# Hand-synchronised five-engine wavelet mix: windowed analysis, per-channel scaling, projection and synthesis over four resident input slots

A Trainium2 kernel in raw Bass, reviewed for correctness before it was run.

## The reference

~~~python
import numpy as np
import jax
import jax.numpy as jnp
def _softmax(x, axis=-1):
    return jax.nn.softmax(x, axis=axis)
def _gelu(x):
    return jax.nn.gelu(x, approximate=True)
def _silu(x):
    return jax.nn.silu(x)
def _sigmoid(x):
    return jax.nn.sigmoid(x)
def _layernorm(x, axis=-1, eps=1e-5):
    m = jnp.mean(x, axis=axis, keepdims=True)
    v = jnp.var(x, axis=axis, keepdims=True)
    return (x - m) / jnp.sqrt(v + eps)
def _scatter_add(tgt, idx, src, axis=0):
    return tgt.at[idx].add(src)
def _segment_sum(src, seg, n):
    return jax.ops.segment_sum(src, seg, n)
kernel_name = 'mk_conv_seq_d1_conv_nhwc64_3f3014'
def setup_inputs(seed: int = 0):
    np.random.seed(seed)
    _w = jnp.asarray
    def _rec_inputs():
        import jax
        import jax.numpy as jnp
        _gk = jax.random.key(seed)
        x = -8.161e-05 + 0.9999 * jax.random.normal(jax.random.fold_in(_gk, 1), (8, 512, 207, 64), jnp.float32)
        return x
    x = _rec_inputs()
    def _L0_conv_setup():
        import jax, jax.numpy as jnp
        import numpy as np
        from jax import lax
        _DEC_LO = np.array([-0.010597401784997278, 0.032883011666982945, 0.030841381835986965, -0.18703481171888114, -0.02798376941698385, 0.6308807679295904, 0.7148465705525415, 0.23037781330885523], dtype=np.float32)
        _DEC_HI = np.array([-0.23037781330885523, 0.7148465705525415, -0.6308807679295904, -0.02798376941698385, 0.18703481171888114, 0.030841381835986965, -0.032883011666982945, -0.010597401784997278], dtype=np.float32)
        _L = 8
        _LEVEL = 3
        _ANA_K = jnp.asarray(np.stack([_DEC_LO[::-1].copy(), _DEC_HI[::-1].copy()]))[:, None, :]
        _SYN_K = jnp.asarray(np.stack([_DEC_LO, _DEC_HI]))[None, :, :]
        def _dwt(sig):
            out = lax.conv_general_dilated(sig[:, None, :], _ANA_K, (2,), [(_L - 2, _L - 1)], dimension_numbers=('NCH', 'OIH', 'NCH'))
            return (out[:, 0], out[:, 1])
        def _idwt(ca, cd):
            lhs = jnp.stack([ca, cd], axis=1)
            out = lax.conv_general_dilated(lhs, _SYN_K, (1,), [(1, 1)], lhs_dilation=(2,), dimension_numbers=('NCH', 'OIH', 'NCH'))
            return out[:, 0]
        key = jax.random.key(seed)
        ks = jax.random.split(key, 4)
        B, T, N, D = (8, 512, 207, 64)
        x = jax.random.normal(ks[0], (B, T, N, D), dtype=jnp.float32)
        component_weights = jax.random.normal(ks[1], (_LEVEL + 1, 1, 1, D, 1), dtype=jnp.float32) * 0.2
        proj_w = jax.random.normal(ks[2], (D, D), dtype=jnp.float32) * (1.0 / np.sqrt(D).astype(np.float32))
        proj_b = jax.random.normal(ks[3], (D,), dtype=jnp.float32) * 0.01
        return {'x': x, 'component_weights': component_weights, 'proj_w': proj_w, 'proj_b': proj_b}
    _L0_conv_all = _L0_conv_setup()
    _L0_conv_in = {k: v for k, v in _L0_conv_all.items() if k in ('component_weights', 'proj_w', 'proj_b', )}
    del _L0_conv_all
    return {
        "x": x,
        "L0_conv_component_weights": _L0_conv_in["component_weights"],
        "L0_conv_proj_w": _L0_conv_in["proj_w"],
        "L0_conv_proj_b": _L0_conv_in["proj_b"],
    }
def reference(x, L0_conv_component_weights, L0_conv_proj_w, L0_conv_proj_b):
    import jax
    import jax.numpy as jnp
    def _L0_conv_ref(x, component_weights, proj_w, proj_b):
        import jax, jax.numpy as jnp
        import numpy as np
        from jax import lax
        _DEC_LO = np.array([-0.010597401784997278, 0.032883011666982945, 0.030841381835986965, -0.18703481171888114, -0.02798376941698385, 0.6308807679295904, 0.7148465705525415, 0.23037781330885523], dtype=np.float32)
        _DEC_HI = np.array([-0.23037781330885523, 0.7148465705525415, -0.6308807679295904, -0.02798376941698385, 0.18703481171888114, 0.030841381835986965, -0.032883011666982945, -0.010597401784997278], dtype=np.float32)
        _L = 8
        _LEVEL = 3
        _ANA_K = jnp.asarray(np.stack([_DEC_LO[::-1].copy(), _DEC_HI[::-1].copy()]))[:, None, :]
        _SYN_K = jnp.asarray(np.stack([_DEC_LO, _DEC_HI]))[None, :, :]
        def _dwt(sig):
            out = lax.conv_general_dilated(sig[:, None, :], _ANA_K, (2,), [(_L - 2, _L - 1)], dimension_numbers=('NCH', 'OIH', 'NCH'))
            return (out[:, 0], out[:, 1])
        def _idwt(ca, cd):
            lhs = jnp.stack([ca, cd], axis=1)
            out = lax.conv_general_dilated(lhs, _SYN_K, (1,), [(1, 1)], lhs_dilation=(2,), dimension_numbers=('NCH', 'OIH', 'NCH'))
            return out[:, 0]
        B, T, N, D = x.shape
        sig = x.transpose(0, 2, 3, 1).reshape(-1, T)
        a = sig
        details = []
        for _ in range(_LEVEL):
            a, d = _dwt(a)
            details.append(d)
        coeffs = [a] + details[::-1]
        w = component_weights.reshape(_LEVEL + 1, D)
        enh = []
        for i, c in enumerate(coeffs):
            m = c.shape[-1]
            enh.append((c.reshape(-1, D, m) * w[i][None, :, None]).reshape(-1, m))
        rec = enh[0]
        for d in enh[1:]:
            rec = _idwt(rec[:, :d.shape[-1]], d)
        Tr = rec.shape[-1]
        if Tr > T:
            rec = rec[:, :T]
        elif Tr < T:
            rec = jnp.pad(rec, ((0, 0), (0, T - Tr)))
        xr = rec.reshape(B, N, D, T).transpose(0, 3, 1, 2)
        return x + xr @ proj_w.T + proj_b
    def _gn(v, G=32, eps=1e-5):
        B_, H_, W_, C_ = v.shape
        g = v.reshape(B_, H_, W_, G, C_ // G)
        m = jnp.mean(g, axis=(1, 2, 4), keepdims=True)
        s = jnp.var(g, axis=(1, 2, 4), keepdims=True)
        return ((g - m) / jnp.sqrt(s + eps)).reshape(v.shape)
    def _ln_c(v, eps=1e-6):
        m = jnp.mean(v, axis=-1, keepdims=True)
        s = jnp.var(v, axis=-1, keepdims=True)
        return (v - m) / jnp.sqrt(s + eps)
    def _ln_t(v, eps=1e-5):
        m = jnp.mean(v, axis=-1, keepdims=True)
        s = jnp.var(v, axis=-1, keepdims=True)
        return (v - m) / jnp.sqrt(s + eps)
    def _to_tokens(v):
        B_, H_, W_, C_ = v.shape
        return v.reshape(B_, H_ * W_, C_)
    def _from_tokens(t, like):
        return t.reshape(like.shape)
    x = _L0_conv_ref(x, L0_conv_component_weights, L0_conv_proj_w, L0_conv_proj_b)
    return x
_drawn_inputs = setup_inputs
def setup_inputs(seed=0):
    import zlib
    import numpy as np
    out = dict(_drawn_inputs(seed))
    spreads = {}
    factors = {'L0_conv_proj_b': 4.73}
    for name, (base, spread) in spreads.items():
        noise = np.random.default_rng([zlib.crc32(name.encode()), seed]).standard_normal(out[name].shape)
        drawn = base * np.exp(spread * noise) if base else spread * noise
        out[name] = jnp.asarray(drawn.astype(out[name].dtype))
    for name, factor in factors.items():
        out[name] = (out[name] * factor).astype(out[name].dtype)
    return out
~~~

## The kernel

A first version; none has passed the check yet.

The kernel replaces the three-level wavelet decomposition and reconstruction along time with two small matrices. They apply to 104-step windows, and neighbouring windows share 20 halo coefficients, which are summed in PSUM. TensorE runs analysis, the 64x64 projection (two nodes side by side in the array's row halves) and synthesis with a ones row for the bias. VectorE scales the coefficients and adds the result into the resident input. ScalarE evacuates the projections, and SP streams units of 18 nodes through four slots while analysis of the next group is interleaved with the current one.

~~~python
import concourse.bass as bass
from concourse import mybir
from contextlib import ExitStack
import numpy as np
BATCH, TIME, NODES, CHANNELS = 8, 512, 207, 64
LEVELS = 3
COMPONENTS = LEVELS + 1
PERIOD = 2 ** LEVELS
WINDOW = 13 * PERIOD
WINDOWS = -(-TIME // WINDOW)
FULL_WINDOWS = TIME // WINDOW
LAST = TIME - FULL_WINDOWS * WINDOW
STEP = WINDOW // PERIOD
CORE = [STEP, STEP, 2 * STEP, 4 * STEP]
HALO = [6, 6, 5, 3]
HALO_COLS = sum(HALO)
COLS = WINDOW + HALO_COLS
ALL_COLS = WINDOWS * WINDOW + HALO_COLS
HALF_COLS = ALL_COLS // 2
CHUNK_NODES = 9
CHUNKS = NODES // CHUNK_NODES
CHUNK = CHUNK_NODES * CHANNELS
UNIT = 2 * CHUNK
UNITS = BATCH * CHUNKS // 2
PAIRS = 3
SIDE = PAIRS * CHANNELS
GROUP = 2 * SIDE
GROUPS = UNIT // GROUP
SLOTS = 4
TURNS = UNITS // SLOTS
COEF_BUFS = 2 * PAIRS
DEC_LO = np.array([-0.010597401784997278, 0.032883011666982945, 0.030841381835986965, -0.18703481171888114,
                   -0.02798376941698385, 0.6308807679295904, 0.7148465705525415, 0.23037781330885523], np.float32)
DEC_HI = np.array([-0.23037781330885523, 0.7148465705525415, -0.6308807679295904, -0.02798376941698385,
                   0.18703481171888114, 0.030841381835986965, -0.032883011666982945, -0.010597401784997278],
                  np.float32)
def level_matrices(n):
    taps = len(DEC_LO)
    m = (n + 2 * taps - 3 - taps) // 2 + 1
    ana = np.zeros((2, m, n))
    syn = np.zeros((2, n, m))
    for f, h in enumerate((DEC_LO, DEC_HI)):
        for k in range(m):
            for j in range(taps):
                t = 2 * k + j - (taps - 2)
                if 0 <= t < n:
                    ana[f, k, t] = h[taps - 1 - j]
        for t in range(n):
            for j in range(taps):
                q = t + j - 1
                if q >= 0 and q % 2 == 0 and q // 2 < m:
                    syn[f, t, q // 2] = h[j]
    return ana, syn
def column_layout():
    cols = []
    for lo, hi in (([0] * 4, HALO), (HALO, CORE), (CORE, [c + h for c, h in zip(CORE, HALO)])):
        for i in range(COMPONENTS):
            cols += [(i, k) for k in range(lo[i], hi[i])]
    return cols
def window_matrices():
    n, to_parent, from_parent = TIME, np.eye(TIME), np.eye(TIME)
    analysis, synthesis = [], []
    for _ in range(LEVELS):
        ana, syn = level_matrices(n)
        analysis.insert(0, ana[1] @ to_parent)
        synthesis.insert(0, from_parent @ syn[1])
        to_parent, from_parent = ana[0] @ to_parent, from_parent @ syn[0]
        n = ana.shape[1]
    analysis.insert(0, to_parent)
    synthesis.insert(0, from_parent)
    t0 = WINDOW
    a = np.zeros((WINDOW, COLS), np.float32)
    s = np.zeros((COLS + 1, WINDOW), np.float32)
    for c, (i, k) in enumerate(column_layout()):
        a[:, c] = analysis[i][CORE[i] + k, t0:t0 + WINDOW]
        s[c, :] = synthesis[i][t0:t0 + WINDOW, CORE[i] + k]
    s[COLS, :] = 1.0
    return a, s
def wavelet_mix(nc, x, comp_w, w_t, bias, analysis_m, synthesis_m, out):
    fp32 = mybir.dt.float32
    ALU = mybir.AluOpType
    ACT = mybir.ActivationFunctionType
    def full_windows(ap):
        return ap[:, 0:FULL_WINDOWS * WINDOW].rearrange(
            "b (w p) (c n) d -> b c p w (n d)", p=WINDOW, n=CHUNK_NODES)
    def last_window(ap):
        return ap[:, FULL_WINDOWS * WINDOW:TIME].rearrange("b p (c n) d -> b c p (n d)", n=CHUNK_NODES)
    x_full, x_last, out_full, out_last = full_windows(x), last_window(x), full_windows(out), last_window(out)
    with ExitStack() as ctx:
        def sb(name, shape):
            return ctx.enter_context(nc.sbuf_tensor(name, shape, fp32))
        def pb(name, shape):
            return ctx.enter_context(nc.psum_tensor(name, shape, fp32))
        def sem(name):
            return ctx.enter_context(nc.semaphore(name))
        x_sb = [sb(f"x_sb{s}", [WINDOW, WINDOWS, UNIT]) for s in range(SLOTS)]
        analysis_sb = sb("analysis_sb", [WINDOW, COLS])
        synthesis_sb = sb("synthesis_sb", [COLS + 1, WINDOW])
        w_sb = sb("w_sb", [2 * CHANNELS, CHANNELS])
        comp_sb = sb("comp_sb", [2 * CHANNELS, COMPONENTS])
        scale_sb = sb("scale_sb", [2 * CHANNELS, ALL_COLS])
        coefs_sb = [sb(f"coefs_sb{i}", [2 * CHANNELS, ALL_COLS]) for i in range(COEF_BUFS)]
        proj_sb = [sb(f"proj_sb{w}", [COLS + 1, GROUP]) for w in range(WINDOWS)]
        coefs_ps = [pb(f"coefs_ps{i}", [2 * CHANNELS, 2, 512]) for i in range(2)]
        proj_ps = pb("proj_ps", [128, 2, 2, 256])
        synth_ps = [pb(f"synth_ps{i}", [128, 512]) for i in range(2)]
        consts_loaded = sem("consts_loaded")
        scale_built = sem("scale_built")
        loaded = [sem(f"loaded{s}") for s in range(SLOTS)]
        stored = [sem(f"stored{s}") for s in range(SLOTS)]
        analysed = sem("analysed")
        scaled = sem("scaled")
        projected = sem("projected")
        proj_copied = sem("proj_copied")
        synthesised = sem("synthesised")
        summed = sem("summed")
        N_CONSTS = 6 + WINDOWS * 2 * PAIRS
        UNIT_DMAS = 4
        def rows(w):
            return WINDOW if w < FULL_WINDOWS else LAST
        block = ctx.enter_context(nc.Block())
        @block.sync
        def _(sp):
            def move_unit(turn, s, store):
                for half in range(2):
                    chunk = turn * (2 * SLOTS) + 2 * s + half
                    b, c = chunk // CHUNKS, chunk % CHUNKS
                    cols = slice(half * CHUNK, (half + 1) * CHUNK)
                    full, last = x_sb[s][:, 0:FULL_WINDOWS, cols], x_sb[s][0:LAST, FULL_WINDOWS, cols]
                    if store:
                        sp.dma_start(out_full[b, c], full).then_inc(stored[s], 16)
                        sp.dma_start(out_last[b, c], last).then_inc(stored[s], 16)
                    else:
                        sp.dma_start(full, x_full[b, c]).then_inc(loaded[s], 16)
                        sp.dma_start(last, x_last[b, c]).then_inc(loaded[s], 16)
            move_unit(0, 0, store=False)
            sp.dma_start(analysis_sb[:, :], analysis_m).then_inc(consts_loaded, 16)
            sp.dma_start(synthesis_sb[:, :], synthesis_m).then_inc(consts_loaded, 16)
            for side in range(2):
                half = slice(side * CHANNELS, (side + 1) * CHANNELS)
                sp.dma_start(w_sb[half, :], w_t).then_inc(consts_loaded, 16)
                sp.dma_start(comp_sb[half, :], comp_w).then_inc(consts_loaded, 16)
            for w in range(WINDOWS):
                for n in range(2 * PAIRS):
                    sp.dma_start(proj_sb[w][COLS:COLS + 1, n * CHANNELS:(n + 1) * CHANNELS],
                                 bias).then_inc(consts_loaded, 16)
            for s in range(1, SLOTS - 1):
                move_unit(0, s, store=False)
            def turn_of(turn, first=False, last=False):
                for s in range(SLOTS):
                    sp.wait_ge(summed, turn * (SLOTS * GROUPS * WINDOWS) + (s + 1) * GROUPS * WINDOWS)
                    move_unit(turn, s, store=True)
                    if s == 0:
                        if not first:
                            sp.wait_ge(stored[SLOTS - 1], turn * (16 * UNIT_DMAS))
                        move_unit(turn, SLOTS - 1, store=False)
                    elif not last:
                        sp.wait_ge(stored[s - 1], turn * (16 * UNIT_DMAS) + 16 * UNIT_DMAS)
                        move_unit(turn + 1, s - 1, store=False)
            turn_of(0, first=True)
            with sp.Fori(1, TURNS - 1) as turn:
                turn_of(turn)
            turn_of(TURNS - 1, last=True)
            for s in range(SLOTS):
                sp.wait_ge(stored[s], TURNS * 16 * UNIT_DMAS)
        @block.gpsimd
        def _(pool):
            pool.wait_ge(consts_loaded, 16 * N_CONSTS)
            at = 0
            for lo, hi, reps in (([0] * 4, HALO, WINDOWS + 1), (HALO, CORE, WINDOWS)):
                for i in range(COMPONENTS):
                    n = hi[i] - lo[i]
                    for r in range(reps):
                        c = r * WINDOW + at
                        last = nc.gpsimd.tensor_copy(scale_sb[:, c:c + n],
                                                     comp_sb[:, i:i + 1].to_broadcast([2 * CHANNELS, n]))
                    at += n
            last.then_inc(scale_built, 1)
        @block.tensor
        def _(pe):
            pe.wait_ge(consts_loaded, 16 * N_CONSTS)
            def analysis_steps(turn, s, g, first):
                unit = turn * SLOTS + s
                done = (unit * GROUPS + g) * PAIRS
                steps = []
                for p in range(PAIRS):
                    ps = coefs_ps[(s * GROUPS * PAIRS + g * PAIRS + p) % 2]
                    parts = []
                    for w in range(WINDOWS):
                        lo, hi = w * WINDOW, w * WINDOW + COLS
                        for bank in range(2):
                            a, z = max(lo, bank * HALF_COLS), min(hi, (bank + 1) * HALF_COLS)
                            if a < z:
                                parts.append((w, bank, a, z))
                    for n, (w, bank, a, z) in enumerate(parts):
                        def issue(p=p, ps=ps, n=n, w=w, bank=bank, a=a, z=z, total=len(parts), parts=parts):
                            if n == 0:
                                if p == 0 and g == 0:
                                    pe.wait_ge(loaded[s], turn * (16 * UNIT_DMAS) + 16 * UNIT_DMAS)
                                if not (first and s == 0 and g == 0 and p < 2):
                                    pe.wait_ge(scaled, done + (p - 1))
                            new = all(q[1] != bank for q in parts[:n])
                            end = all(q[1] != bank for q in parts[n + 1:])
                            col = g * GROUP + 2 * p * CHANNELS
                            pair = x_sb[s][0:rows(w), w, col:col + 2 * CHANNELS]
                            mm = nc.tensor.matmul(ps[:, bank, a - bank * HALF_COLS:z - bank * HALF_COLS], pair,
                                                  analysis_sb[0:rows(w), a - w * WINDOW:z - w * WINDOW],
                                                  start=new, stop=end, skip_group_check=True)
                            if n == total - 1:
                                mm.then_inc(analysed, 1)
                        steps.append(issue)
                return steps
            def project(turn, s, g, w, first):
                done = (turn * SLOTS + s) * GROUPS + g
                local = (s * GROUPS + g) * WINDOWS + w
                if not (first and local < 2):
                    pe.wait_ge(proj_copied, done * WINDOWS + (w - 1))
                for p in range(PAIRS):
                    if w == 0:
                        pe.wait_ge(scaled, done * PAIRS + p + 1)
                    coefs = coefs_sb[((s * GROUPS + g) * PAIRS + p) % COEF_BUFS]
                    for side in range(2):
                        half = slice(side * CHANNELS, (side + 1) * CHANNELS)
                        mm = nc.tensor.matmul(
                            proj_ps[0:COLS, side, local % 2, p * CHANNELS:(p + 1) * CHANNELS],
                            coefs[half, w * WINDOW:w * WINDOW + COLS], w_sb[half, :], start=True, stop=True)
                mm.then_inc(projected, 1)
            def synthesise(turn, s, g, w, first):
                done = (turn * SLOTS + s) * GROUPS + g
                local = (s * GROUPS + g) * WINDOWS + w
                pe.wait_ge(proj_copied, done * WINDOWS + (w + 1))
                if not (first and local < 2):
                    pe.wait_ge(summed, done * WINDOWS + (w - 1))
                nc.tensor.matmul(synth_ps[local % 2][0:rows(w), 0:GROUP], synthesis_sb[:, 0:rows(w)],
                                 proj_sb[w][:, :], start=True, stop=True).then_inc(synthesised, 1)
            def turn_of(turn, first=False, last=False):
                for s in range(SLOTS):
                    for g in range(GROUPS):
                        if g + 1 < GROUPS:
                            ahead = analysis_steps(turn, s, g + 1, first)
                        elif s + 1 < SLOTS:
                            ahead = analysis_steps(turn, s + 1, 0, first)
                        else:
                            ahead = [] if last else analysis_steps(turn + 1, 0, 0, False)
                        def analyse(n):
                            for _ in range(min(n, len(ahead))):
                                ahead.pop(0)()
                        project(turn, s, g, 0, first)
                        analyse(4)
                        project(turn, s, g, 1, first)
                        analyse(4)
                        synthesise(turn, s, g, 0, first)
                        project(turn, s, g, 2, first)
                        analyse(4)
                        synthesise(turn, s, g, 1, first)
                        project(turn, s, g, 3, first)
                        analyse(4)
                        synthesise(turn, s, g, 2, first)
                        project(turn, s, g, 4, first)
                        analyse(2)
                        synthesise(turn, s, g, 3, first)
                        synthesise(turn, s, g, 4, first)
            for step in analysis_steps(0, 0, 0, True):
                step()
            turn_of(0, first=True)
            with pe.Fori(1, TURNS - 1) as turn:
                turn_of(turn)
            turn_of(TURNS - 1, last=True)
        @block.scalar
        def _(act):
            act.wait_ge(consts_loaded, 16 * N_CONSTS)
            def turn_of(turn, first=False):
                for s in range(SLOTS):
                    for g in range(GROUPS):
                        for w in range(WINDOWS):
                            done = ((turn * SLOTS + s) * GROUPS + g) * WINDOWS
                            local = (s * GROUPS + g) * WINDOWS + w
                            act.wait_ge(projected, done + (w + 1))
                            if not (first and local < WINDOWS):
                                act.wait_ge(synthesised, done + (w + 1 - WINDOWS))
                            nc.scalar.activation(
                                proj_sb[w][0:COLS, :].rearrange("k (p side e) -> k side p e", side=2, e=CHANNELS),
                                proj_ps[0:COLS, :, local % 2, 0:SIDE].rearrange("k side (p e) -> k side p e", p=PAIRS),
                                ACT.Copy).then_inc(proj_copied, 1)
            turn_of(0, first=True)
            with act.Fori(1, TURNS) as turn:
                turn_of(turn)
        @block.vector
        def _(dve):
            dve.wait_ge(scale_built, 1)
            def scale_pair(turn, s, g, p, first):
                done = (turn * SLOTS + s) * GROUPS + g
                local = (s * GROUPS + g) * PAIRS + p
                dve.wait_ge(analysed, done * PAIRS + (p + 1))
                if p == 0 and not (first and s * GROUPS + g < 2):
                    dve.wait_ge(projected, done * WINDOWS - WINDOWS)
                nc.vector.tensor_tensor(
                    coefs_sb[local % COEF_BUFS][:, :].rearrange("c (bank k) -> c bank k", bank=2),
                    coefs_ps[local % 2][:, :, 0:HALF_COLS],
                    scale_sb[:, :].rearrange("c (bank k) -> c bank k", bank=2), ALU.mult).then_inc(scaled, 1)
            def add_window(turn, s, g, w):
                done = ((turn * SLOTS + s) * GROUPS + g) * WINDOWS
                local = (s * GROUPS + g) * WINDOWS + w
                dve.wait_ge(synthesised, done + (w + 1))
                cols = x_sb[s][0:rows(w), w, g * GROUP:(g + 1) * GROUP]
                nc.vector.tensor_tensor(cols, synth_ps[local % 2][0:rows(w), 0:GROUP], cols,
                                        ALU.add).then_inc(summed, 1)
            def turn_of(turn, first=False, last=False):
                for s in range(SLOTS):
                    for g in range(GROUPS):
                        def scale_ahead(p):
                            if g + 1 < GROUPS:
                                scale_pair(turn, s, g + 1, p, first)
                            elif s + 1 < SLOTS:
                                scale_pair(turn, s + 1, 0, p, first)
                            elif not last:
                                scale_pair(turn + 1, 0, 0, p, False)
                        scale_ahead(0)
                        add_window(turn, s, g, 0)
                        scale_ahead(1)
                        add_window(turn, s, g, 1)
                        add_window(turn, s, g, 2)
                        scale_ahead(2)
                        add_window(turn, s, g, 3)
                        add_window(turn, s, g, 4)
            for p in range(PAIRS):
                scale_pair(0, 0, 0, p, True)
            turn_of(0, first=True)
            with dve.Fori(1, TURNS - 1) as turn:
                turn_of(turn)
            turn_of(TURNS - 1, last=True)
def kernel(x, L0_conv_component_weights, L0_conv_proj_w, L0_conv_proj_b):
    import concourse.bacc as bacc
    from concourse.bass_utils import run_bass_kernel_spmd
    analysis_m, synthesis_m = window_matrices()
    arrays = {
        "x": np.ascontiguousarray(x),
        "comp_w": np.ascontiguousarray(np.asarray(L0_conv_component_weights).reshape(COMPONENTS, CHANNELS).T),
        "w_t": np.ascontiguousarray(np.asarray(L0_conv_proj_w).T),
        "bias": np.ascontiguousarray(np.asarray(L0_conv_proj_b).reshape(1, CHANNELS)),
        "analysis_m": analysis_m,
        "synthesis_m": synthesis_m,
    }
    nc = bacc.Bacc("TRN2", target_bir_lowering=False, num_devices=1)
    args = [nc.dram_tensor(name, a.shape, mybir.dt.from_np(a.dtype), kind="ExternalInput").ap()
            for name, a in arrays.items()]
    out = nc.dram_tensor("out", (BATCH, TIME, NODES, CHANNELS), mybir.dt.float32, kind="ExternalOutput").ap()
    wavelet_mix(nc, *args, out)
    result = run_bass_kernel_spmd(nc, [arrays], core_ids=[0])
    return result.results[0]["out"]
~~~

## The check

The check is the build for the chip, then a run in the instruction-level simulator with its race detector on. The run must end, and the outputs must be finite and agree with the reference within bounds. The ways it can end:

A. it passes
B. a data race: two accesses to the same memory (SBUF, PSUM or DRAM) that nothing orders, a PSUM bank conflict among them
C. a semaphore race: a wait that different increments can meet, or an increment or clear that is not ordered with a wait and can change what the wait sees
D. deadlock or hang: instructions wait on each other for ever, whether the build finds the cycle, the simulator stops, or the run times out
E. NaN or inf turns up in an output or on the way
F. wrong values: finite, but they differ from the reference by more than the check allows
G. a read of memory that was never written or still holds another tile's data, or an access out of bounds
H. the build refuses the kernel: no space, an operand or instruction that the hardware rules do not allow, or a check of the builder such as low-precision accumulation
I. the chip stops the program with an error

## The review, before the run

**Matrices.** A level-3 coefficient k reads x from 8k-42 to 8k+7, so six coefficients reach into the previous window. Levels 2 and 1 give five and three, which matches `HALO = [6, 6, 5, 3]`. Synthesis of 104 outputs needs indices up to 18, 18, 30 and 54, which are the ends of CORE+HALO. Coefficient 70 of the last window would start at x = 518 and is zero, so both edges agree with the reference.

**Space.** SBUF takes about 116 KB per partition. PSUM takes 4 banks for `coefs_ps`, 2 for `proj_ps` and 2 for `synth_ps`, exactly eight.

**Analysis accumulation.** The 540 columns split at 270 into six matmuls. The first matmul in each bank has `start=new`, and the others add on halo columns and overwrite fresh ones. Every column that DVE reads is written. The steps are 18, and `analyse` issues 4+4+4+4+2.

**`coefs_ps`.** PE waits `scaled >= done + (p - 1)`, so pair P-2 has been read. The two buffers occupy different banks. Safe.

**`coefs_sb`.** There are six buffers, two groups. DVE waits `projected >= done * WINDOWS - WINDOWS`, so group G-2 is finished. Safe.

**`proj_sb`.** ACT waits `synthesised` for n-5. The bias row at partition 124 comes from DMAs counted in `N_CONSTS` = 36, and ACT writes only rows 0:124. Safe.

**`synth_ps`.** PE waits `summed` for n-2, and the two buffers have one bank each. Safe.

**`x_sb`.** A store waits for 15 sums per unit, and a reload waits for the full 64 of `stored`. `loaded` is waited on at its full total, so no partial DMA count can satisfy it. Rows 96:104 of window 4 are neither written nor read.

**Deadlock.** The next group's pair 0 ends at step 6, before synthesis 0. Pair 1 ends at step 12, before synthesis 1. Step 13 needs only the first look-ahead scale. Pair 2 ends before synthesis 3, which needs only adds 0 and 1. No cycle appears. Per-turn counts (36, 60) keep the buffer parity, and the loops cover turns 0 to 22.

**`proj_ps`, the place that deserves least trust.** Its shape is `[128, 2, 2, 256]` fp32, indexed `[0:COLS, side, local % 2, ...]`. One `side` is 2x256 fp32 = 2 KB, a whole bank. `side` therefore selects the bank, which keeps the two row tiles apart, while `local % 2` only selects a half of that bank. Both halves of the double buffer live in the same two banks.

Project n waits `proj_copied >= done * WINDOWS + (w - 1)`, which is n-1, so only copies through n-2 are complete. Copy n-1 reads both banks through `proj_ps[0:COLS, :, local % 2, 0:SIDE]`. For project 1, nothing earlier on PE waits for copy 0, because synthesis 0 comes later. For project 2, synthesis 0 covers copy 0 but not copy 1. The bytes are disjoint, but the bank and quadrants are the same, and a PE write and an ACT read are unordered.

The Trainium skill's page "PSUM — Partial Sum Buffer" says that two engines on one bank and quadrant collide even at disjoint columns, and that the guard must be per bank. The four analysis matmuls between projections often separate the accesses in time, but they are not an order. In the last group of the last turn `ahead` is `[]`, so project 1 follows project 0 directly while ACT starts copy 0. A detector that compares times rather than order would also have an overlap to see there.

A wait for `proj_copied >= n` before project n would close it, as would separate banks per parity, though ten banks would then be needed.

**Remaining doubts.** `chunk // CHUNKS` and `chunk % CHUNKS` on a loop register could be refused at build. If the detector compares only bytes, nothing else found would stop the kernel. Numerics are fp32 throughout.

Chances: A 24, B 62, C 2, D 2, E 1, F 2, G 1, H 5, I 1.
Forecast: B.

## The result

The version failed with a data race.

~~~text
PsumBankConflict: PSUM bank conflict (core 0): Activation READ(proj_ps) and the earlier PE WRITE(proj_ps) both use PSUM bank 4, partitions 0-31, and nothing orders them: the earlier instruction is PE instruction #33 and engine Activation is only synchronized with PE instructions through #24. Two engines may not access one 2048-byte PSUM bank within the same 32-partition quadrant at the same time, reads included and whether or not their bytes overlap (here partitions 0-123 on PE and 0-123 on Activation): the bank is one single-ported RAM per partition and the hardware does not arbitrate. On trn2 the NEFF runs to completion and NRT reports TRAINIUM_NC_ERROR_TYPE_PSUM_COLLISION (NRT_EXEC_COMPLETED_WITH_ERR, code 1004), a colliding read can return corrupted data and a colliding Activation or DVE write is mostly dropped; measured for every pairing of a PE write, an Activation read or write and a DVE read or write in one block, clean across quadrants and across banks. Order the two with a semaphore wait, or put them on different banks. (neuron-cc's scheduler fences such pairs, in a pass concourse does not run; Tile serializes the accesses to each PSUM bank.)
Prior Instruction I-599 :  PE Matmult out=[dt.float32@proj_ps_set+384:[[1024, 124], [1, 64]]] in=[dt.float32@w_sb_set:[[64, 64], [1, 64]], dt.float32@coefs_sb2_set+104:[[540, 64], [1, 124]]] start_tensor_calc=True stop_tensor_calc=True tile_size=(64, 128) tile_position=(0, 0) 
Current Instruction I-3580 : ACT Activation wait:S[projected]>=1 out=[dt.float32@proj_sb0_set:[[384, 124], [64, 2], [128, 3], [1, 64]]] in=[dt.float32@proj_ps_set:[[1024, 124], [512, 2], [1, 192]], 0, 1, 0] func=ActivationFunctionType.Copy  update:S[proj_copied]++1
~~~

## The repair

A later version passed the same check. Against the failing version:

~~~diff
--- before.py
+++ after.py
@@ -101,8 +101,8 @@
         scale_sb = sb("scale_sb", [2 * CHANNELS, ALL_COLS])
         coefs_sb = [sb(f"coefs_sb{i}", [2 * CHANNELS, ALL_COLS]) for i in range(COEF_BUFS)]
         proj_sb = [sb(f"proj_sb{w}", [COLS + 1, GROUP]) for w in range(WINDOWS)]
-        coefs_ps = [pb(f"coefs_ps{i}", [2 * CHANNELS, 2, 512]) for i in range(2)]
-        proj_ps = pb("proj_ps", [128, 2, 2, 256])
+        coefs_ps = pb("coefs_ps", [2 * CHANNELS, 2, 512])
+        proj_ps = [pb(f"proj_ps{i}", [128, 2, 512]) for i in range(2)]
         synth_ps = [pb(f"synth_ps{i}", [128, 512]) for i in range(2)]
         consts_loaded = sem("consts_loaded")
         scale_built = sem("scale_built")
@@ -184,7 +184,6 @@
                 done = (unit * GROUPS + g) * PAIRS
                 steps = []
                 for p in range(PAIRS):
-                    ps = coefs_ps[(s * GROUPS * PAIRS + g * PAIRS + p) % 2]
                     parts = []
                     for w in range(WINDOWS):
                         lo, hi = w * WINDOW, w * WINDOW + COLS
@@ -193,17 +192,17 @@
                             if a < z:
                                 parts.append((w, bank, a, z))
                     for n, (w, bank, a, z) in enumerate(parts):
-                        def issue(p=p, ps=ps, n=n, w=w, bank=bank, a=a, z=z, total=len(parts), parts=parts):
+                        def issue(p=p, n=n, w=w, bank=bank, a=a, z=z, total=len(parts), parts=parts):
                             if n == 0:
                                 if p == 0 and g == 0:
                                     pe.wait_ge(loaded[s], turn * (16 * UNIT_DMAS) + 16 * UNIT_DMAS)
-                                if not (first and s == 0 and g == 0 and p < 2):
-                                    pe.wait_ge(scaled, done + (p - 1))
+                                if not (first and s == 0 and g == 0 and p == 0):
+                                    pe.wait_ge(scaled, done + p)
                             new = all(q[1] != bank for q in parts[:n])
                             end = all(q[1] != bank for q in parts[n + 1:])
                             col = g * GROUP + 2 * p * CHANNELS
                             pair = x_sb[s][0:rows(w), w, col:col + 2 * CHANNELS]
-                            mm = nc.tensor.matmul(ps[:, bank, a - bank * HALF_COLS:z - bank * HALF_COLS], pair,
+                            mm = nc.tensor.matmul(coefs_ps[:, bank, a - bank * HALF_COLS:z - bank * HALF_COLS], pair,
                                                   analysis_sb[0:rows(w), a - w * WINDOW:z - w * WINDOW],
                                                   start=new, stop=end, skip_group_check=True)
                             if n == total - 1:
@@ -222,7 +221,7 @@
                     for side in range(2):
                         half = slice(side * CHANNELS, (side + 1) * CHANNELS)
                         mm = nc.tensor.matmul(
-                            proj_ps[0:COLS, side, local % 2, p * CHANNELS:(p + 1) * CHANNELS],
+                            proj_ps[local % 2][0:COLS, side, p * CHANNELS:(p + 1) * CHANNELS],
                             coefs[half, w * WINDOW:w * WINDOW + COLS], w_sb[half, :], start=True, stop=True)
                 mm.then_inc(projected, 1)
             def synthesise(turn, s, g, w, first):
@@ -242,22 +241,22 @@
                             ahead = analysis_steps(turn, s + 1, 0, first)
                         else:
                             ahead = [] if last else analysis_steps(turn + 1, 0, 0, False)
-                        def analyse(n):
-                            for _ in range(min(n, len(ahead))):
+                        def analyse_pair():
+                            for _ in range(len(ahead) // pairs_left[0] if ahead else 0):
                                 ahead.pop(0)()
+                            pairs_left[0] -= 1
+                        pairs_left = [PAIRS]
+                        analyse_pair()
                         project(turn, s, g, 0, first)
-                        analyse(4)
                         project(turn, s, g, 1, first)
-                        analyse(4)
                         synthesise(turn, s, g, 0, first)
+                        analyse_pair()
                         project(turn, s, g, 2, first)
-                        analyse(4)
                         synthesise(turn, s, g, 1, first)
                         project(turn, s, g, 3, first)
-                        analyse(4)
+                        analyse_pair()
                         synthesise(turn, s, g, 2, first)
                         project(turn, s, g, 4, first)
-                        analyse(2)
                         synthesise(turn, s, g, 3, first)
                         synthesise(turn, s, g, 4, first)
             for step in analysis_steps(0, 0, 0, True):
@@ -280,7 +279,7 @@
                                 act.wait_ge(synthesised, done + (w + 1 - WINDOWS))
                             nc.scalar.activation(
                                 proj_sb[w][0:COLS, :].rearrange("k (p side e) -> k side p e", side=2, e=CHANNELS),
-                                proj_ps[0:COLS, :, local % 2, 0:SIDE].rearrange("k side (p e) -> k side p e", p=PAIRS),
+                                proj_ps[local % 2][0:COLS, :, 0:SIDE].rearrange("k side (p e) -> k side p e", p=PAIRS),
                                 ACT.Copy).then_inc(proj_copied, 1)
             turn_of(0, first=True)
             with act.Fori(1, TURNS) as turn:
@@ -296,7 +295,7 @@
                     dve.wait_ge(projected, done * WINDOWS - WINDOWS)
                 nc.vector.tensor_tensor(
                     coefs_sb[local % COEF_BUFS][:, :].rearrange("c (bank k) -> c bank k", bank=2),
-                    coefs_ps[local % 2][:, :, 0:HALF_COLS],
+                    coefs_ps[:, :, 0:HALF_COLS],
                     scale_sb[:, :].rearrange("c (bank k) -> c bank k", bank=2), ALU.mult).then_inc(scaled, 1)
             def add_window(turn, s, g, w):
                 done = ((turn * SLOTS + s) * GROUPS + g) * WINDOWS
@@ -319,8 +318,8 @@
                         add_window(turn, s, g, 0)
                         scale_ahead(1)
                         add_window(turn, s, g, 1)
+                        scale_ahead(2)
                         add_window(turn, s, g, 2)
-                        scale_ahead(2)
                         add_window(turn, s, g, 3)
                         add_window(turn, s, g, 4)
             for p in range(PAIRS):
~~~

## Which parts matter

Each of these was run through the same check:

- only the part of the repair at lines 104 to 105 (from `coefs_ps = [pb(f"coefs_ps{i}", [2 * CHANNELS, 2, 512]) for i in range(`) of the failing version: was refused by the build ("IndexError: too many indices for AP: access pattern is 2-dimensional, but 3 were indexed /   line 348, in kernel: wavelet_mix(nc, *args, out) /   line 179, in wavelet_mix: @block.tensor")
- only the part of the repair at lines 225 to 225 (from `proj_ps[0:COLS, side, local % 2, p * CHANNELS:(p + 1) * CHANNELS],`) of the failing version: was refused by the build ("IndexError: slice (Some(0), Some(124), None) for dimension 0 is out of range [0, 2] for [2, 2, 256] /   line 179, in wavelet_mix: @block.tensor /   line 265, in _: turn_of(0, first=True)")
- only the part of the repair at lines 245 to 283 (from `def analyse(n):`) of the failing version: was refused by the build ("IndexError: slice (Some(0), Some(124), None) for dimension 0 is out of range [0, 2] for [2, 2, 256] /   line 348, in kernel: wavelet_mix(nc, *args, out) /   line 269, in wavelet_mix: @block.scalar")
- the repair without its part at lines 187 to 196 (from `ps = coefs_ps[(s * GROUPS * PAIRS + g * PAIRS + p) % 2]`) of the failing version: passed the check
- the repair without its part at lines 299 to 323 (from `coefs_ps[local % 2][:, :, 0:HALF_COLS],`) of the failing version: was refused by the build ("IndexError: too many indices for AP: access pattern is 2-dimensional, but 3 were indexed /   line 347, in kernel: wavelet_mix(nc, *args, out) /   line 287, in wavelet_mix: @block.vector")

## Why

**The fault.** `proj_ps = pb("proj_ps", [128, 2, 2, 256])` is written as `proj_ps[0:COLS, side, local % 2, ...]`. One step of `side` is 2 x 256 fp32, which is 2048 bytes or one bank. So `side` picks the bank, and `local % 2` picks only a half of it. The two halves of the double buffer share both banks.

TensorE guards project n with `pe.wait_ge(proj_copied, done * WINDOWS + (w - 1))`. That covers copies up to n-2, which is enough for bytes of the same parity. Copy n-1 may still be reading the other half of the same two banks.

**How the message arises.** The instruction numbers fit a count of TensorE matmuls.
- The opening analysis issues 3 pairs x 6 = 18 matmuls.
- Project 0 issues 6 more and increments `projected` on #24.
- `analyse(4)` takes #25 to #28, and project 1 takes #29 to #34.

In project 1 the order is p, then side, so #33 is p = 2, side 0. Its output offset confirms this: 384 = 256 (parity 1) + 2 x 64. Its coefficient offset of 104 is window 1.

The Activation instruction waits `projected>=1`, reads `proj_ps` from offset 0 and writes `proj_sb0`, so it is copy 0. Its wait orders it after #24 only. For project 1 the `proj_copied` wait is skipped by `first and local < 2`, and synthesis 0 comes later on TensorE. Nothing orders #33 with copy 0, and both use bank 4.

The gap is not confined to the start. In every group, projects 1 to 4 are unordered with the copy just before them, because in the running count synthesis n-2, the last before project n where there is one, waits only for copy n-2. Project 0 of a later group is safe, because the previous group's synthesis 4 waits for its copy 4.

**What removes it.** `proj_ps` becomes a list of two `[128, 2, 512]` tensors, and the indices on TensorE and ScalarE change to `proj_ps[local % 2]`. Project n and copy n-1 now use different banks. Project n and copy n-2 share banks, and the unchanged wait orders them. This is a cure, because the conflicting accesses no longer meet on a bank.

Two two-bank buffers would bring the total to ten banks, so `coefs_ps` shrinks from two tensors to one. That in turn calls for the stricter `scaled` wait (`done + p`) and for the plain `coefs_ps[...]` on TensorE and VectorE. These lines pay for the banks and do not act on the reported conflict.

**What the part runs show.** The repair without lines 187 to 196 passed. Those lines only drop `ps` and its default argument, which nothing uses once the matmul names `coefs_ps`. That run does not test the changed wait, which lies after line 196.

The declarations alone, the TensorE index alone, the part at 245 to 283 alone, and the repair without 299 to 323 were all refused by the build over mismatched indices. They show only that declarations and indices must change together.

**What is not settled.** No run separates the regrouping into `analyse_pair` or the moved `scale_ahead(2)` from index changes that the build requires. By trace, the old order with one `coefs_ps` shows no cycle, so both look like scheduling choices (not run). Keeping the old layout, raising the wait to `proj_copied >= n` before project n, and narrowing its skip to `first and local < 1` so that project 1 waits too, should also order the pair (not run).

## On a chip

Yes, when the two accesses overlap in time: the Trainium skill's page "PSUM — Partial Sum Buffer" reports TensorE-write against ScalarE-read on one bank and quadrant as a measured collision, even at disjoint columns. The run completes with status 1004, and the colliding read mostly returns wrong data, which here would pass through `proj_sb` into the output. Whether the four analysis matmuls keep the accesses apart on a chip is not shown.

## The review in hindsight

The review was right. The deciding step was to turn the shape `[128, 2, 2, 256]` into bytes and see that "`local % 2` only selects a half of that bank", then to read the `proj_copied` wait as covering copies through n-2 only. It named the pair that the tool reported, project 1 against copy 0.

Two small points remain. It pointed to the last group of the last turn as the clearest overlap, while the report came from the first group, with four analysis matmuls in between: the message speaks of synchronisation, so the hedge about a detector that compares times was not needed. It also stated the n-1 gap for every n without closing project 0, which the previous group's synthesis 4 covers.

Its remark that separate banks would need ten is correct for the layout as it stood. The repair made room by giving up the second `coefs_ps`.

## What to carry to other kernels

For each double-buffered PSUM tile, multiply out the strides and check whether the parity index moves to another 2 KB bank or only within one. A wait of depth two protects bytes, but two engines also conflict on a shared bank and quadrant, so for halves of one bank check that each access is also ordered with the other engine's access to the other half, for example by a wait of depth one, or give the halves banks of their own. When a buffer gains banks, recount all eight, and tighten the waits of any buffer that was reduced to make room.
